# A change to a kernel

A Trainium2 kernel in raw Bass. Each change is traced through the code before it is run; then its result is given, and at the end why.

## The inputs

The reference program's inputs, by name, type and shape:

~~~text
x: float32 [16, 128, 160, 160]
L0_conv_proj_w: float32 [64, 128]
L0_conv_dw1_w3: float32 [64, 1, 3, 3]
L0_conv_dw1_b3: float32 [64]
L0_conv_dw1_w5: float32 [64, 1, 5, 5]
L0_conv_dw1_b5: float32 [64]
L0_conv_dw2_w7: float32 [64, 1, 7, 7]
L0_conv_dw2_b7: float32 [64]
L0_conv_dw2_w9: float32 [64, 1, 9, 9]
L0_conv_dw2_b9: float32 [64]
L0_conv_dw2_w11: float32 [64, 1, 11, 11]
L0_conv_dw2_b11: float32 [64]
L0_conv_att1_w: float32 [2, 64]
L0_conv_att1_b: float32 [2]
L0_conv_att2_w: float32 [3, 64]
L0_conv_att2_b: float32 [3]
L0_conv_sp_w: float32 [2, 2, 7, 7]
L0_conv_sp_b: float32 [2]
~~~

## The kernel

This version passes the check below. Parts that the changes do not touch are left out, as marked.

~~~python
from contextlib import ExitStack
import concourse.bass as bass
from concourse import mybir
ALU = mybir.AluOpType
ACT = mybir.ActivationFunctionType
AX = mybir.AxisListType
F32 = mybir.dt.float32
I32 = mybir.dt.int32
H = W = 160
PIX = H * W
C, C2 = 128, 64
K1 = (3, 5)
K2 = (7, 9, 11)
Q1 = 4
RIN1, ROUT1 = 32, 28
NB1 = 6
T1 = W // Q1
TO1 = T1 + 1
N1 = NB1 * TO1
J1 = 11
WB1 = 8 * RIN1
G = 4
NG = C2 // G
WH = W // 2
FW = 16
NF = WH // FW
NFS = NB1 * NF
XCR = 3
MAPS_AFTER = 8
RR, CC = 6, 10
PB = RR * CC
BR, BK = 9, 6
NPHS = (5, 4)
SL = 270
SLO = 243
TY, TJ = 23, 20
WS2 = 360
SHIFTS = ((0, 0), (-1, 0), (1, 0), (0, 1), (-1, 1), (1, 1))
NT = 27
NU2 = 5
ROWS2 = 18
NU1 = 16
PX1 = 80
SPB = 40
W1B = 5
MEAN_STEPS, ROUTE_STEPS = 17, 30
EARLY = 6
STEPS2 = 9 * NU2
AFTER = {pair: [] for pair in range(C2 // 2)}
for _u, _pair in zip(range(EARLY, NU1), (0, 3, 6, 9, 12, 15, 18, 21, 24, 27)):
    AFTER[_pair].append(("f1", _u))
AFTER[3].insert(0, ("gt", 0))
for _c in range((STEPS2 + 1) // 2):
    AFTER[4 + _c - (_c + 1) // 5].append(("f2", _c))
AFTER_LAST = {pair: [] for pair in range(C2 // 2)}
AFTER_LAST[0] = [("gt", 0), ("f1", 0)]
for _c in range((STEPS2 + 1) // 2):
    AFTER_LAST[1 + _c].append(("f2", _c))
for _u in range(1, NU1):
    AFTER_LAST[2 * _u].append(("f1", _u))
def conv_block(nc, x, proj_w, w1, b1, w2, b2, att1_w, att1_b, att2_w, att2_b, sp_w, sp_b, out):
    B = x.shape[0]
    ctx = ExitStack()
    with ctx:
        def sb(name, shape, dt=F32):
            return ctx.enter_context(nc.sbuf_tensor(name, shape, dt))
        def sem(name):
            return ctx.enter_context(nc.semaphore(name))
        def dram(name, shape, dt=F32):
            return nc.dram_tensor(name, shape, dt).ap()
        pad1_d = dram("pad1_d", (2 * C2 * J1, 64))
        padsp_d = dram("padsp_d", (28, 128))
        band1_d = dram("band1_d", (RIN1, 2, C2, J1 * 32))
        bandsp_d = dram("bandsp_d", (48, 28, 64))
        tab2_d = dram("tab2_d", (3, C2, TJ, TY * CC))
        w2_d = dram("w2_d", (3, 64, C2, WS2))
        bias_d = dram("bias_d", (2, C2))
        nat_d = dram("nat_d", (B, H, W, C2))
        strip_d = dram("strip_d", (3, BK, 54, 30 * C2))
        map1_d = dram("map1_d", (B, 2, 168, W))
        map2_d = dram("map2_d", (B, 2, 168, W))
        gate_d = dram("gate_d", (B, 168, W))
        X = sb("X", [128, NB1, TO1, C2])
        L = sb("L", [128, SL * C2])
# ... lines 85 to 91 stand in the diff
        binf = [RA[:, 2880 + 1080 * q:2880 + 1080 * q + 1080] for q in range(2)]
        xc = [RA[:, 512 * q:512 * q + 512] for q in range(XCR)]
        Mt = RA[0:NT, 1536:3696].rearrange("p (m z) -> p m z", m=2)
        nat1 = RA[:, 1536:2496]
        m1 = RA[:, 3696:4336].rearrange("p (b w) -> p b w", b=4)
        XE = Xf[:, 2624:10144]
        at = [[t[0:PX1, 1280 * q:1280 * q + 1280].rearrange("p (r j c) -> p r j c", r=2, j=10) for q in range(2)] for t in (RA, XE)]
        pr = [[t[0:PX1, 2560 + 1280 * q:2560 + 1280 * q + 1280] for q in range(2)] for t in (RA, XE)]
        xf = [RE[:, 0:ROWS2 * W], RO[:, 0:ROWS2 * W]]
        MM = sb("MM", [128, 1464])
        w1t = [t.rearrange("p (c z) -> p c z", c=2) for t in [RE[:, 2880 + 704 * j:2880 + 704 * j + 704] for j in range(3)]
               + [MM[:, 704 * j:704 * j + 704] for j in range(2)]]
        xa = [[t[:, 800 * q:800 * q + 800] for q in range(3)] for t in (RX[:, 13120:15520], XE[:, 5120:7520])]
        sg = RO[64:64 + SPB, 0:1280].rearrange("p (o n) -> p o n", o=2)
        Gt = RO[0:NT, 0:1080]
        Gp = RO[0:NT, 1080:2232].rearrange("p (f z) -> p f z", f=9)
        Lc = L[:, :].rearrange("p (n c) -> p n c", c=C2)
        ident = sb("ident", [128, 128])
        wsp = sb("wsp", [128, 7, 128])
        minc = sb("minc", [128, 4, W + 6])
        M1 = MM[:, 0:492].rearrange("p (m z) -> p m z", m=2)
        M2 = MM[:, 492:978].rearrange("p (m z) -> p m z", m=2)
        M2a = MM[:, 978:1464].rearrange("p (m z) -> p m z", m=2)
        mask = sb("mask", [32, 18])
        G1 = sb("G1", [PX1, NU1, 2, 10])
        G2s = sb("G2s", [128, SL])
        wn1 = sb("wn1", [C2, 34])
        projt = sb("projt", [C, C2])
        a1t = sb("a1t", [C2, 2])
        a2t = sb("a2t", [C2, 3])
        b1n = sb("b1n", [C2, 2])
        b2n = sb("b2n", [C2, 3])
        attb = sb("attb", [1, 5])
        spbt = sb("spbt", [128, 2])
        bias1 = sb("bias1", [128, C2])
        part = sb("part", [128, NB1, 6])
        stats = sb("stats", [128, 5, 5])
        psx = sb("psx", [C2, 5, 5])
        srow = sb("srow", [C2, 5, 5])
        swin = sb("swin", [C2, 5, 5])
        wmul = sb("wmul", [C2, 25 + 9])
        pooled = sb("pooled", [C2, 3])
        lg = sb("lg", [1, 32])
        idx = sb("idx", [1, 4], I32)
        tab2 = L[0:C2, 0:3 * TJ * TY * CC].rearrange("p (v j y u) -> p v j y u", v=3, j=TJ, y=TY)
        pad2 = L[0:C2, 13800:13800 + 3 * TY * 29].rearrange("p (v y z) -> p v y z", v=3, y=TY)
        pad1 = L[0:C2, 15801:15801 + 2 * J1 * 64].rearrange("p (v j z) -> p v j z", v=2, j=J1)
        padsp = RA[0:1, 0:28 * 128].rearrange("p (r z) -> p r z", z=128)
        btile = RA[0:C2, 3584:3584 + 3 * WS2].rearrange("p (v z) -> p v z", v=3)
        spw = RA[0:1, 4664:4664 + 196]
        wnat = RS[0:C2, 0:285]
        psA = [ctx.enter_context(nc.psum_tensor(f"psA{i}", [128, 512], F32)) for i in range(2)]
        psB = [ctx.enter_context(nc.psum_tensor(f"psB{i}", [128, 512], F32)) for i in range(2)]
        psC = [ctx.enter_context(nc.psum_tensor(f"psC{i}", [128, 512], F32)) for i in range(4)]
        waits_met = sem("waits_met")
        s_wnat = sem("s_wnat")
        s_memset = sem("s_memset")
        s_zeroed = sem("s_zeroed")
        s_pad = sem("s_pad")
        pad1_stored = sem("pad1_stored")
        pads_stored = sem("pads_stored")
        tab2_stored = sem("tab2_stored")
        s_band1 = sem("s_band1")
        s_band = sem("s_band")
        s_tables = sem("s_tables")
        s_wsp = sem("s_wsp")
        s_ones = sem("s_ones")
        pad2_done = sem("pad2_done")
        psum_set = sem("psum_set")
        ident_zero = sem("ident_zero")
        ident_ready = sem("ident_ready")
        x_loaded = [sem(f"x_loaded{i}") for i in range(3)]
        x_zeroed = sem("x_zeroed")
        x_summed = sem("x_summed")
        proj_mm = sem("proj_mm")
        xc_ready = sem("xc_ready")
        turn_mm = sem("turn_mm")
        proj_evac = sem("proj_evac")
        stats_ready = sem("stats_ready")
        stats_mm = sem("stats_mm")
# ... lines 172 to 176 left out
        idx_taken = sem("idx_taken")
        bias_loaded = sem("bias_loaded")
        w1_loaded = [sem(f"w1_loaded{i}") for i in range(W1B)]
        w1_steps = sem("w1_steps")
        w1_ready = sem("w1_ready")
        conv1_mm = sem("conv1_mm")
        conv1_evac = sem("conv1_evac")
        red1_steps = sem("red1_steps")
        nat1_ready = sem("nat1_ready")
        map1_stored = sem("map1_stored")
        att1_stored = sem("att1_stored")
        strip_stored = sem("strip_stored")
        landed = sem("landed")
        w2_loaded = [sem(f"w2_loaded{i}") for i in range(4)]
        w2_doubled = sem("w2_doubled")
        bin_ready = sem("bin_ready")
        conv2_mm = sem("conv2_mm")
        conv2_evac = sem("conv2_evac")
        red2_parts = sem("red2_parts")
        red2_joined = sem("red2_joined")
        red2_steps = sem("red2_steps")
        map2_mm = sem("map2_mm")
        map2_evac = sem("map2_evac")
        map2_stored = sem("map2_stored")
        min_loaded = sem("min_loaded")
        min_steps = sem("min_steps")
        sp_mm = sem("sp_mm")
        sig_done = sem("sig_done")
        gate_sum = sem("gate_sum")
        gate_stored = sem("gate_stored")
        g1_loaded = sem("g1_loaded")
        g2_loaded = sem("g2_loaded")
        g2_spread = sem("g2_spread")
        g2_mm = sem("g2_mm")
        g2_ready = sem("g2_ready")
        att2_gated = sem("att2_gated")
        f2_mm = sem("f2_mm")
        f2_add = sem("f2_add")
        xf_loaded = [sem(f"xf_loaded{i}") for i in range(2)]
        out2_stored = [sem(f"out2_stored{i}") for i in range(2)]
        at_loaded = [sem(f"at_loaded{i}") for i in range(2)]
        xa_loaded = [sem(f"xa_loaded{i}") for i in range(3)]
        pr_ready = sem("pr_ready")
        early_at = [sem(f"early_at{i}") for i in range(2)]
        early_xa = [sem(f"early_xa{i}") for i in range(3)]
        early_stored = [sem(f"early_stored{i}") for i in range(3)]
        f1_mm = sem("f1_mm")
        f1_add = sem("f1_add")
        out1_stored = [sem(f"out1_stored{i}") for i in range(3)]
        X2 = (32 + 32 + 16, 32 + 32)
        NZ = 12
        ST1, SST, LND, MP2 = 16 * 24, 16 * 18, 16 * 24, 16 * 12
        def wait(eng, s, value):
            if isinstance(value, int) and value <= 0:
                return
            eng.wait_ge(s, value)
        def wait_alone(eng, s, value):
            if isinstance(value, int) and value <= 0:
                return
            eng.wait_ge(s, value)
            eng.sem_inc(waits_met)
        def repeat(eng, lo, hi, body, written=0):
            for i in range(lo, min(lo + written, hi)):
                body(i)
            if lo + written < hi:
                with eng.Fori(lo + written, hi) as i:
                    body(i)
        class Turn:
            def __init__(self, s):
                fixed = isinstance(s, int)
                self.s, self.m, self.n, self.k = s, s - 2, s - 3, s - 1
                self.new = not fixed or s < B
                self.two = not fixed or 2 <= s <= B + 1
                self.one = not fixed or 3 <= s <= B + 1
                if fixed and s == B + 1:
                    self.n = B - 1
                self.also = fixed and s == B
                self.after = AFTER_LAST if fixed and s == B + 1 else AFTER
                self.conv2 = not fixed or 1 <= s <= B
                self.next = not fixed or s + 1 < B
# ... lines 257 to 267 stand in the diff
        def view(ap, offset, dims):
            return bass.AP(ap.tensor, ap.offset + offset, [list(ap.ap[0])] + [list(d) for d in dims])
        def wait_x(eng, s, b):
            eng.wait_ge(x_loaded[XBUF[b]], 16 * (XPER[XBUF[b]] * s + XNTH[b]))
        def w1_count(s, pair):
            return 16 * ((7 if pair % W1B < 2 else 6) * s + pair // W1B + 1)
        def begin_of(n):
            return 0 if isinstance(n, int) and n >= B - 2 else EARLY
        def place(n, u):
            return 1 if u < EARLY or (isinstance(n, int) and n >= B - 3) else 0
        def among(lo, hi, ring, q):
            return sum(1 for u in range(lo, hi) if u % ring == q)
        def before(n, ring, q):
            full = 1 if isinstance(n, int) and n == B - 1 else 0
            return among(EARLY, NU1, ring, q) * (n - full) + full * among(0, NU1, ring, q)
        def is_early(n, u):
            return u < begin_of(n)
        def at_wait(eng, n, u):
            q = u % 2
            if is_early(n, u):
                eng.wait_ge(early_at[q], 16 * (among(0, EARLY, 2, q) * n + u // 2 + 1))
            else:
                eng.wait_ge(at_loaded[q], 16 * (before(n, 2, q) + among(begin_of(n), u + 1, 2, q)))
        def xa_wait(eng, n, u):
            q = u % 3
            if is_early(n, u):
                eng.wait_ge(early_xa[q], 32 * (among(0, EARLY, 3, q) * n + u // 3 + 1))
            else:
                eng.wait_ge(xa_loaded[q], 32 * (before(n, 3, q) + among(begin_of(n), u + 1, 3, q)))
        def xf_count(m, u):
            return X2[u % 2] * m + (32 * (u // 2 + 1) if u < 4 else 80)
        def row_groups(r):
            return ((0, 48), (48, 6 if r == 0 else 5))
        block = ctx.enter_context(nc.Block())
        @block.sync
        def _(sp):
            sp.dma_start(xbuf[2][:, :, :], x[0, :, 2 * ROUT1 - 2:2 * ROUT1 + 30, :]).then_inc(x_loaded[2], 16)
            with nc.allow_non_contiguous_dma(reason="small weights, once"):
                o = 0
                for n, w in enumerate((*w1, *w2)):
                    kk = w.shape[2] * w.shape[3]
                    src = w.rearrange("c a h w -> c (a h w)")
                    sp.dma_start(wnat[:, o:o + kk], src).then_inc(s_wnat, 16)
                    if n < 2:
                        sp.dma_start(wn1[:, o:o + kk], src).then_inc(s_wnat, 16)
                    o += kk
                sp.dma_start(spw[:, :], bass.AP(sp_w.tensor, sp_w.offset, [[196, 1], [1, 196]])).then_inc(s_wnat, 16)
                sp.dma_start(projt[:, :], proj_w.rearrange("o c -> c o")).then_inc(s_wnat, 16)
                sp.dma_start(a1t[:, :], att1_w.rearrange("o c -> c o")).then_inc(s_wnat, 16)
                sp.dma_start(a2t[:, :], att2_w.rearrange("o c -> c o")).then_inc(s_wnat, 16)
                for v in range(2):
                    sp.dma_start(b1n[:, v:v + 1], bass.AP(b1[v].tensor, 0, [[1, C2], [1, 1]])).then_inc(s_wnat, 16)
                for v in range(3):
                    sp.dma_start(b2n[:, v:v + 1], bass.AP(b2[v].tensor, 0, [[1, C2], [1, 1]])).then_inc(s_wnat, 16)
                sp.dma_start(attb[:, 0:2], bass.AP(att1_b.tensor, 0, [[2, 1], [1, 2]])).then_inc(s_wnat, 16)
                sp.dma_start(attb[:, 2:5], bass.AP(att2_b.tensor, 0, [[3, 1], [1, 3]])).then_inc(s_wnat, 16)
                sp.dma_start(spbt[:, :], bass.AP(sp_b.tensor, 0, [[0, 128], [1, 2]])).then_inc(s_wnat, 16)
                for v in range(2):
                    sp.dma_start(bias_d[v:v + 1, :], bass.AP(b1[v].tensor, 0, [[C2, 1], [1, C2]])).then_inc(s_wnat, 16)
            def expand(band, pad, rows, n, width, done):
                sp.dma_start(bass.AP(band.tensor, 0, [[width, n], [n * width, rows], [1, width]]),
                             bass.AP(pad.tensor, width - 1, [[2 * width, n], [-1, rows], [1, width]])).then_inc(done, 16)
            sp.wait_ge(pad1_stored, 16)
            expand(band1_d, pad1_d, RIN1, 2 * C2 * J1, 32, s_band1)
            sp.wait_ge(pads_stored, 16 * 5)
            expand(bandsp_d, padsp_d, 48, 28, 64, s_band)
            sp.wait_ge(s_band, 16)
            sp.wait_ge(s_memset, 2)
            for i in range(2):
                sp.dma_start(wsp[64 * i:64 * i + 48, :, :].rearrange("p k (o z) -> p (k o) z", o=2),
                             bandsp_d[:, 14 * i:14 * i + 14, :]).then_inc(s_wsp, 16)
            sp.wait_ge(tab2_stored, 16)
            for v in range(3):
                for rr in range(RR):
                    for dc in range(2):
                        src = bass.AP(tab2_d.tensor, (v * C2 * TJ + CC * dc) * TY * CC + (5 - rr) * CC,
                                      [[TY * CC, CC], [TJ * TY * CC, C2], [1, 180]])
                        sp.dma_start(w2_d[v, CC * rr:CC * rr + CC, :, 180 * dc:180 * dc + 180], src).then_inc(s_tables, 16)
            def store_map2(m):
                for mm in range(2):
# ... lines 348 to 370 left out
            def load_xf(m, u):
                for par in range(2 if u < 4 else 1):
                    n = min(ROWS2, H - 36 * u - 18 * par)
                    sp.dma_start(xf[u % 2][64 * par:64 * par + 64, 0:n * W],
                                 x[m, C2:C, 36 * u + 18 * par:36 * u + 18 * par + n, :].rearrange("c h w -> c (h w)")
                                 ).then_inc(xf_loaded[u % 2], 16)
            def store_xf(m, u):
                sp.wait_ge(f2_add, 45 * m + 9 * (u + 1))
                for par in range(2 if u < 4 else 1):
                    n = min(ROWS2, H - 36 * u - 18 * par)
                    sp.dma_start(out[m, C2:C, 36 * u + 18 * par:36 * u + 18 * par + n, :].rearrange("c h w -> c (h w)"),
                                 xf[u % 2][64 * par:64 * par + 64, 0:n * W]).then_inc(out2_stored[u % 2], 16)
            def load_gate(m):
                wait_alone(sp, gate_sum, m + 1)
                sp.dma_start(gate_d[m, 0:H, :].rearrange("(b i) w -> i b w", i=SPB),
                             sg[:, 0, :].rearrange("p (b w) -> p b w", w=W)).then_inc(gate_stored, 16)
                wait_alone(sp, gate_stored, 16 * (m + 1))
                for cg in range(2):
                    for k in range(3):
                        n = 10 if (cg, k) == (1, 2) else 30
                        src = bass.AP(gate_d.tensor, m * (168 * W) + 90 * cg + 30 * k, [[18 * W, BR], [W, 18], [1, n]])
                        dst = Gt[k:NT:3, 540 * cg:540 * cg + 540].rearrange("p (r j) -> p r j", j=30)[:, :, 0:n]
                        sp.dma_start(dst, src).then_inc(g2_loaded, 16)
            def land(s, bc):
                for p, po, r, lo, hi in ((0, 0, 0, 0, 192), (1, 0, 0, 192, 320), (1, 128, 1, 0, 64), (2, 0, 1, 64, 256)):
                    src = bass.AP(strip_d.tensor, (p * BK + bc) * 54 * 1920 + po, [[192, PB], [6 * 1920, BR], [1, hi - lo]])
                    sp.dma_start(Lc[64 * r:64 * r + PB].rearrange("p (n f) c -> p n (f c)", f=5)[:, BR * bc:BR * bc + BR, lo:hi],
                                 src).then_inc(landed, 16)
            def store_att1(s):
                wait_alone(sp, conv1_evac, 32 * (s + 1))
                for b in range(NB1):
                    n = min(ROUT1, H - ROUT1 * b)
                    for k in range(Q1):
                        t0, j = (1 if k < 2 else 0), (k + 2) % 4
                        dst = bass.AP(nat_d.tensor, s * (PIX * C2) + (ROUT1 * b * W + j) * C2, [[W * C2, n], [Q1 * C2, T1], [1, C2]])
                        sp.dma_start(dst, X[32 * k:32 * k + n, b, t0:t0 + T1, :]).then_inc(att1_stored, 16)
            def load_x2(s):
                sp.dma_start(xsb[2][:, :, :], x[s, :, 2 * ROUT1 - 2:2 * ROUT1 + 30, :]).then_inc(x_loaded[2], 16)
            def early_load_at(m, u):
                sp.dma_start(at[1][u % 2].rearrange("p r j c -> p r (j c)"),
                             bass.AP(nat_d.tensor, m * (PIX * C2) + u * (10 * W * C2), [[10 * C2, PX1], [5 * W * C2, 2], [1, 640]])
                             ).then_inc(early_at[u % 2], 16)
            def early_load_xa(m, u):
                for k in range(2):
                    src = bass.AP(x.tensor, m * (C * PIX) + u * (10 * W) + 5 * W * k, [[PIX, C2], [1, 800]])
                    sp.dma_start(xa[1][u % 3][64 * k:64 * k + 64, :], src).then_inc(early_xa[u % 3], 16)
            def early_store(m, u):
                wait_alone(sp, f1_add, 32 * m + 2 * u + 2)
                for k in range(2):
                    dst = bass.AP(out.tensor, m * (C * PIX) + u * (10 * W) + 5 * W * k, [[PIX, C2], [1, 800]])
                    sp.dma_start(dst, xa[1][u % 3][64 * k:64 * k + 64, :]).then_inc(early_stored[u % 3], 16)
            def begin_early(m):
                for u in range(2):
                    early_load_at(m, u)
                for u in range(3):
                    early_load_xa(m, u)
            def early_pieces(m):
                for u in range(EARLY):
                    if u + 2 < EARLY:
                        wait_alone(sp, pr_ready, 16 * m + u + 1)
                        early_load_at(m, u + 2)
                    early_store(m, u)
                    if u >= 1 and u + 2 < EARLY:
                        q = (u + 2) % 3
                        wait_alone(sp, early_stored[q], 32 * (among(0, EARLY, 3, q) * m + (u - 1) // 3 + 1))
                        early_load_xa(m, u + 2)
            def make_strips(s):
                wait_alone(sp, landed, LND * s)
                if isinstance(s, int) and s == 0:
                    sp.wait_ge(s_zeroed, 16 * NZ)
                for p in range(3):
                    for p0, n in row_groups(p):
                        d0 = p * BK * 54 * 1920 + p0 * 1920
                        f0 = s * (PIX * C2) + (p + 3 * p0) * W * C2
                        for do, fo, strips, run in ((54 * 1920, 15 * C2, 4, 1920), (15 * C2, 0, 1, 960), (5 * 54 * 1920, 135 * C2, 1, 1600)):
                            mid = [[54 * 1920, strips]] if strips > 1 else []
                            mid2 = [[1920, strips]] if strips > 1 else []
                            sp.dma_start(bass.AP(strip_d.tensor, d0 + do, [[1920, n]] + mid + [[1, run]]),
                                         bass.AP(nat_d.tensor, f0 + fo, [[3 * W * C2, n]] + mid2 + [[1, run]])).then_inc(strip_stored, 16)
            def load_g1(m):
                wait_alone(sp, pr_ready, 16 * m)
                sp.dma_start(G1[:, :, :, :].rearrange("p u r j -> p (u r) j"),
                             bass.AP(gate_d.tensor, m * (168 * W), [[10, PX1], [800, 32], [1, 10]])).then_inc(g1_loaded, 16)
            def turn(t):
                s, m = t.s, t.m
# ... lines 456 to 463 stand in the diff
                        load_g1(m)
                    if t.conv2:
                        wait_alone(sp, strip_stored, SST * s)
                    for u in range(NU2):
                        store_xf(m, u)
                        if t.conv2:
                            land(s - 1, u)
                        if u < 3:
                            wait_alone(sp, out2_stored[u % 2], xf_count(m, u))
                            load_xf(m, u + 2)
                    if t.conv2:
                        land(s - 1, 5)
                elif t.conv2:
                    sp.wait_ge(s_ones, 1)
                    wait_alone(sp, strip_stored, SST * s)
                    for bc in range(BK):
                        land(s - 1, bc)
                if t.new:
                    store_att1(s)
                if t.two and (t.new or t.conv2):
                    load_g1(m)
                if t.new:
                    wait_alone(sp, att1_stored, ST1 * (s + 1))
                    wait_alone(sp, red1_steps, s + 1)
                    if t.early:
                        begin_early(m)
                    if t.next:
                        load_x2(s + 1)
                    if t.early:
                        early_pieces(m)
                    make_strips(s)
            samples(sp, turn)
            for q in range(2):
                sp.wait_ge(out2_stored[q], X2[q] * B)
            sp.wait_ge(s_tables, 16 * 36)
            sp.wait_ge(g1_loaded, 16 * B)
            for q in range(3):
                sp.wait_ge(early_stored[q], 32 * among(0, EARLY, 3, q) * (B - 2))
        @block.gpsimd
        def _(pool):
# ... lines 504 to 510 stand in the diff
            nc.gpsimd.memset(G2s[:, :], 1.0).then_inc(s_memset, 1)
            pool.wait_ge(ident_zero, 1)
            nc.gpsimd.affine_select(ident[:, :], ident[:, :], [[-1, 128]], ALU.not_equal, 1.0, base=0,
                                    channel_multiplier=1).then_inc(ident_ready, 1)
            pool.wait_ge(s_memset, 2)
            nc.gpsimd.affine_select(mask[:, 16:18], mask[:, 16:18], [[0, 2]], ALU.is_ge, 0.0, base=23,
                                    channel_multiplier=-1).then_inc(s_memset, 1)
            pool.wait_ge(s_memset, 3)
            pool.wait_ge(ident_ready, 1)
# ... lines 520 to 531 stand in the diff
                    wait_alone(pool, proj_mm, NF * (NB1 * s + done))
            def load_x(s, b):
                free_x(s, b)
                lo, hi = max(0, ROUT1 * b - 2), min(H, ROUT1 * b + 30)
                i0 = lo - (ROUT1 * b - 2)
                pool.dma_start(xsb[b][:, i0:i0 + hi - lo, :], x[s, :, lo:hi, :]).then_inc(x_loaded[XBUF[b]], 16)
            def zero_rows(s, b):
                free_x(s, b)
                rows = slice(0, 2) if b == 0 else slice(H - (ROUT1 * b - 2), RIN1)
                nc.gpsimd.memset(xsb[b][:, rows, :], 0.0).then_inc(x_zeroed, 1)
                wait_alone(pool, x_zeroed, 2 * s + (1 if b == 0 else 2))
            load_x(0, 0)
            load_x(0, 1)
            def zero(dst, parts, times, n):
                pool.dma_start(dst, view(minc[0:parts, :, :], 0, [[0, times], [1, n]])).then_inc(s_zeroed, 16)
            sd = strip_d.tensor
            for half in range(2):
                zero(bass.AP(sd, 480 * half, [[1920, 54], [BK * 54 * 1920, 3], [1, 480]]), 54, 3, 480)
            zero(bass.AP(sd, 5 * 54 * 1920 + 1600, [[1920, 54], [BK * 54 * 1920, 3], [1, 320]]), 54, 3, 320)
            for p in range(1, 3):
                zero(bass.AP(sd, ((p * BK + 1) * 54 + 53) * 1920, [[54 * 1920, 4], [480, 4], [1, 480]]), 4, 4, 480)
            zero(bass.AP(sd, (BK * 54 + 53) * 1920 + 960, [[BK * 54 * 1920, 2], [480, 2], [1, 480]]), 2, 2, 480)
            zero(bass.AP(sd, ((BK + 5) * 54 + 53) * 1920, [[BK * 54 * 1920, 2], [400, 4], [1, 400]]), 2, 4, 400)
            for md in (map1_d, map2_d):
                zero(bass.AP(md.tensor, 0, [[168 * W, 2 * B], [240, 2], [1, 240]]), 2 * B, 2, 240)
                zero(bass.AP(md.tensor, 163 * W, [[168 * W, 2 * B], [400, 2], [1, 400]]), 2 * B, 2, 400)
            zero(bass.AP(gate_d.tensor, 160 * W, [[168 * W, B], [640, 2], [1, 640]]), B, 2, 640)
            def set_ones():
                pool.wait_ge(tab2_stored, 16)
                nc.gpsimd.memset(L[:, :], 1.0).then_inc(s_ones, 1)
                pool.wait_ge(s_ones, 1)
            def double_w2(k, h, j):
                wait_alone(pool, w2_loaded[j], 16 * (k * 8 + h + 1))
                nc.gpsimd.tensor_copy(w2t[j][64:128, :, :], w2t[j][0:64, :, :]).then_inc(w2_doubled, 1)
            def store_map1(s):
                wait_alone(pool, nat1_ready, s + 1)
                for m in range(2):
                    v = nat1[64 + 32 * m:64 + 32 * m + 28, :].rearrange("p (b w) -> p b w", w=W)
                    d = map1_d[s, m, 3:3 + 140, :].rearrange("(b i) w -> i b w", i=ROUT1)
                    pool.dma_start(d, v[:, 0:5, :]).then_inc(map1_stored, 16)
                    pool.dma_start(map1_d[s, m, 143:163, :], v[0:20, 5, :]).then_inc(map1_stored, 16)
            def load_at(n, u):
                pool.dma_start(at[place(n, u)][u % 2].rearrange("p r j c -> p r (j c)"),
                               bass.AP(nat_d.tensor, n * (PIX * C2) + u * (10 * W * C2), [[10 * C2, PX1], [5 * W * C2, 2], [1, 640]])
                               ).then_inc(at_loaded[u % 2], 16)
            def load_xa(n, u):
                for k in range(2):
                    src = bass.AP(x.tensor, n * (C * PIX) + u * (10 * W) + 5 * W * k, [[PIX, C2], [1, 800]])
                    pool.dma_start(xa[place(n, u)][u % 3][64 * k:64 * k + 64, :], src).then_inc(xa_loaded[u % 3], 16)
            def store_xa(n, u):
                wait_alone(pool, f1_add, 32 * n + 2 * u + 2)
                for k in range(2):
                    dst = bass.AP(out.tensor, n * (C * PIX) + u * (10 * W) + 5 * W * k, [[PIX, C2], [1, 800]])
                    pool.dma_start(dst, xa[place(n, u)][u % 3][64 * k:64 * k + 64, :]).then_inc(out1_stored[u % 3], 16)
            def begin1(t, n):
                s, m, u0 = t.s, t.m, begin_of(n)
                wait_alone(pool, f1_mm, 32 * n + 2 * u0)
                if place(n, u0):
                    pool.wait_ge(att1_stored, ST1 * B)
                    pool.wait_ge(red1_steps, B)
                    for q in range(3):
                        pool.wait_ge(early_stored[q], 32 * among(0, EARLY, 3, q) * (B - 2))
                else:
                    wait_alone(pool, map1_stored, 64 * s)
                    wait_alone(pool, turn_mm, NFS * (s + 1))
                    wait_alone(pool, x_summed, NB1 * (s + 1))
                    wait_alone(pool, min_steps, 3 * (m + 1))
                for u in range(u0, u0 + 2):
                    load_at(n, u)
                for u in range(u0, u0 + 2):
                    wait_alone(pool, out1_stored[u % 3], 32 * before(n, 3, u % 3))
                    load_xa(n, u)
            def piece1(n, u):
                if u < NU1 - 2:
                    wait_alone(pool, pr_ready, 16 * n + u + 1)
                    load_at(n, u + 2)
                    q = (u + 2) % 3
                    wait_alone(pool, out1_stored[q], 32 * (before(n, 3, q) + among(begin_of(n), u + 2, 3, q)))
                    load_xa(n, u + 2)
                store_xa(n, u)
            def turn(t):
                s, n, k = t.s, t.n, t.k
                if t.new:
                    for b in range(3, NB1):
                        if b == NB1 - 1:
                            zero_rows(s, b)
                        load_x(s, b)
                if isinstance(s, int) and s == 0:
                    set_ones()
                if t.one:
                    begin1(t, n)
                    for u in range(begin_of(n), NU1):
# ... lines 624 to 636 stand in the diff
                        piece1(n + 1, g)
                        if g < NG - 2:
                            for p in range(2):
                                double_w2(k, (g + 2) // 2, 2 * (g % 2) + p)
                elif t.conv2:
                    def pairs(h):
                        for j in range(4):
                            double_w2(k, h, j)
                    repeat(pool, 1, 8, pairs)
                if t.conv2:
                    wait_alone(pool, w2_doubled, 32 * (k + 1))
                if t.new:
                    store_map1(s)
            samples(pool, turn)
            for q in range(3):
                pool.wait_ge(out1_stored[q], 32 * (before(B - 1, 3, q) + among(0, NU1, 3, q)))
            pool.wait_ge(map1_stored, 64 * B)
            pool.wait_ge(s_zeroed, 16 * NZ)
        @block.scalar
        def _(act):
            act.wait_ge(s_pad, 1)
            act.dma_start(pad1_d.rearrange("(v c j) z -> c v (j z)", v=2, c=C2),
                          pad1.rearrange("p v j z -> p v (j z)")).then_inc(pad1_stored, 16)
            act.wait_ge(s_pad, 3)
            act.dma_start(padsp_d.rearrange("(a r) z -> a r z", a=1), padsp).then_inc(pads_stored, 16)
            for r in range(PB, 64):
                act.dma_start(w2_d[:, r, :, :].rearrange("v c z -> c v z"), btile).then_inc(pads_stored, 16)
            act.wait_ge(s_pad, 4)
            act.dma_start(tab2_d.rearrange("v c j z -> c v (j z)"), tab2.rearrange("p v j y u -> p v (j y u)")).then_inc(tab2_stored, 16)
            def drain(s, f, n):
                act.wait_ge(proj_mm, n + 1)
                wait(act, turn_mm, n - XCR + 1)
                nc.scalar.activation(xc[f % XCR], psA[f % 2][:, :], ACT.Identity).then_inc(xc_ready, 1)
            def evac_proj(s, f, n):
                b, k = divmod(f, NF)
                act.wait_ge(turn_mm, n + 1)
                dst = X[:, b, 0:T1, :].rearrange("p (v t) c -> p t v c", v=2)[:, 4 * k:4 * k + 4, :, :]
                nc.scalar.activation(dst, psB[f % 2][:, :].rearrange("p (t v c) -> p t v c", t=4, v=2),
                                     ACT.Identity).then_inc(proj_evac, 1)
            def project(s):
                n0 = NFS * s
                if isinstance(s, int) and s == 0:
                    act.wait_ge(pads_stored, 16 * 5)
                drain(s, 0, n0)
                wait_alone(act, red1_steps, s)
                wait_alone(act, att1_stored, ST1 * s)
                for f in range(1, NFS):
                    if f == NF + 1:
                        for q in range(3):
                            wait_alone(act, early_stored[q], 32 * among(0, EARLY, 3, q) * (s - 2))
                    if f == 4 * NF + 1:
                        wait_alone(act, x_summed, NB1 * s + 3)
                    drain(s, f, n0 + f)
                    evac_proj(s, f - 1, n0 + f - 1)
                evac_proj(s, NFS - 1, n0 + NFS - 1)
            def load_w1(pair, v1):
                act.dma_start(w1t[pair % W1B][0:32, :, :].rearrange("p c z -> p (c z)"),
                              band1_d[:, v1, 2 * pair:2 * pair + 2, :].rearrange("p c z -> p (c z)")).then_inc(w1_loaded[pair % W1B], 16)
            def widen_w1(s, pair):
                t = w1t[pair % W1B]
                wait_alone(act, w1_loaded[pair % W1B], w1_count(s, pair))
                nc.scalar.activation(t[32:64, :, 32:352], t[0:32, :, 0:320], ACT.Identity).then_inc(w1_steps, 1)
            def double_w1(s, pair):
                t = w1t[pair % W1B]
                wait_alone(act, w1_steps, 32 * s + pair + 1)
                nc.scalar.activation(t[64:128, :, 96:352], t[0:64, :, 32:288], ACT.Identity).then_inc(w1_ready, 1)
            def evac_conv1(s, pair):
                for ch in range(2):
                    c = 2 * pair + ch
                    ins = nc.scalar.activation(X[:, :, :, c:c + 1].rearrange("p b t c -> p (b t c)"),
                                               psA[pair % 2][:, ch * N1:(ch + 1) * N1], ACT.Identity, bias=bias1[:, c:c + 1])
                ins.then_inc(conv1_evac, 1)
            def sigmoids(m):
                wait_alone(act, out2_stored[1], X2[1] * m)
                wait_alone(act, x_summed, NB1 * min(m + 3, B) if isinstance(m, int) else NB1 * (m + 3))
                for hf in range(2):
                    act.wait_ge(sp_mm, 2 * m + hf + 1)
                    for o in range(2):
                        ins = nc.scalar.activation(sg[:, o, 320 * hf:320 * hf + 320], psB[hf][64 * o:64 * o + SPB, 0:320],
                                                   ACT.Sigmoid, bias=spbt[64 * o:64 * o + SPB, o:o + 1])
# ... lines 717 to 732 left out
            def turn(t):
                s, m, n, k = t.s, t.m, t.n, t.k
                if t.new:
# ... lines 736 to 738 left out
                if t.new:
# ... lines 740 to 753 left out
                for g in range(NG):
                    if t.new:
                        for pair in (2 * g, 2 * g + 1):
                            wait_alone(act, conv1_mm, s * 32 + pair + 1)
# ... lines 758 to 764 left out
                    if g == NG - 2 and t.conv2:
# ... lines 766 to 772 left out
                        last = 2 if t.new else 1
# ... lines 774 to 794 left out
        def _(pe):
            pe.wait_ge(s_wnat, 16 * 21)
            def project(s, b, k):
                n = (s * NB1 + b) * NF + k
                if k == 0:
                    wait_x(pe, s, b)
                    if b == 0 or b == NB1 - 1:
                        pe.wait_ge(x_zeroed, 2 * s + (1 if b == 0 else 2))
# ... lines 803 to 807 left out
                ins.then_inc(proj_mm, 1)
            def turn_x(s, b, k):
                f = b * NF + k
# ... lines 811 to 826 left out
            def project_all(t):
# ... lines 828 to 831 left out
                fills = [(b, k) for b in range(NB1) for k in range(NF)]
# ... lines 833 to 856 left out
            def conv1(s, pair):
# ... lines 858 to 867 left out
                ins.then_inc(conv1_mm, 1)
# ... lines 869 to 905 left out
            def conv2(k, g, q, h):
                wait_alone(pe, bin_ready, 16 * k + g + 1)
                src = binf[q].rearrange("p (c f k b) -> p c f k b", c=G, f=5, k=BK)
                for p in range(2):
                    wait_alone(pe, w2_doubled, 32 * k + 4 * h + 2 * q + p + 1)
# ... lines 911 to 926 left out
            def turn(t):
                s, m, n, k = t.s, t.m, t.n, t.k
                if t.new:
# ... lines 930 to 942 left out
                for pair in range(C2 // 2):
                    if t.new:
# ... lines 945 to 963 left out
                if t.conv2:
# ... lines 965 to 975 left out
                    elif t.early:
# ... lines 977 to 989 left out
        def _(dve):
# ... lines 991 to 1024 left out
            def take_x(s, b):
                wait_x(dve, s, b)
                own = slice(2, 2 + (ROUT1 if b < NB1 - 1 else H - ROUT1 * (NB1 - 1)))
                xs = xsb[b]
                if b == 0 or b == NB1 - 1:
                    dve.wait_ge(x_zeroed, 2 * s + (1 if b == 0 else 2))
# ... lines 1031 to 1036 left out
                nc.vector.tensor_reduce(part[:, b, 0:1], xs[:, own, :], AX.XY, ALU.add).then_inc(x_summed, 1)
            def stats_total(s):
                dve.wait_ge(x_summed, NB1 * (s + 1))
# ... lines 1040 to 1100 left out
            def spread1(s):
                dve.wait_ge(red1_steps, s + 1)
                wait_alone(dve, map1_stored, 64 * s)
                for m in range(2):
                    a = M1[:, m, :].rearrange("p (b t) -> p b t", t=TO1)
                    d = nat1[64 + 32 * m:64 + 32 * m + ROUT1, :].rearrange("p (b t k) -> p b t k", b=NB1, k=Q1)
# ... lines 1107 to 1215 left out
            def turn(t):
# ... lines 1217 to 1219 left out
                if t.new:
                    for b in range(2, NB1 - 1):
# ... lines 1222 to 1224 left out
                if t.new:
                    take_x(s, NB1 - 1)
# ... lines 1227 to 1231 left out
                if t.one and (t.new or t.conv2):
# ... lines 1233 to 1235 left out
                for pair in range(C2 // 2):
                    for what, u in t.after[pair]:
# ... lines 1238 to 1241 left out
                        if what != "f1" and t.two:
                            if what == "gt":
# ... lines 1244 to 1246 left out
                                if not t.new and not t.conv2:
# ... lines 1248 to 1253 left out
                if t.new:
                    reduce1(s)
                if t.next:
# ... lines 1257 to 1269 left out
                elif t.early:
# ... lines 1271 to 1285 left out
                elif t.conv2:
# ... lines 1287 to 1289 left out
                if t.new:
# ... lines 1291 to 1318 left out
~~~

## The check

Each version is built for the chip and then run in the instruction-level simulator with its race detector on. The run must end, and the outputs must be finite and agree with the reference within bounds. A version can fail by a data race, a semaphore race, a deadlock, NaN or inf, wrong values, a read of memory that it has not written, or a refusal by the build. The simulator fills memory that was never written with NaN and refuses most reads of bytes that still belong to an earlier tile.

## Change 1, to the kernel above

~~~diff
--- before.py
+++ after.py
@@ -85,7 +85,7 @@
         RX = sb("RX", [128, 15680])
         RA, RE, RO, RS = RX[:, 0:5120], RX[:, 5120:10240], RX[:, 10240:15360], RX[:, 15360:15680]
         Xf = X[:, :, :, :].rearrange("p b t c -> p (b t c)")
-        xbuf = [t.rearrange("p (i w) -> p i w", w=W) for t in (RE, RO, Xf[:, 10496:15616])]
+        xbuf = [t.rearrange("p (i w) -> p i w", w=W) for t in (RO, RE, Xf[:, 10496:15616])]
         XBUF, XNTH, XPER = (0, 1, 2, 0, 1, 0), (1, 1, 1, 2, 2, 3), (3, 2, 1)
         xsb = [xbuf[q] for q in XBUF]
         w2t = [RA[:, 720 * j:720 * j + 720].rearrange("p (c z) -> p c z", c=2) for j in range(4)]
@@ -257,11 +257,7 @@
                 self.first = 1 if fixed and s <= 1 else 0
                 self.early = self.two and self.new
         def samples(eng, body):
-            for s in range(4):
-                body(Turn(s))
-            with eng.Fori(4, B - 1) as s:
-                body(Turn(s))
-            for s in range(B - 1, B + 2):
+            for s in range(B + 2):
                 body(Turn(s))
         def neg_step(ap, count):
             return bass.AP(ap.tensor, ap.offset, [list(ap.ap[0]), [-1, count]])
@@ -456,8 +452,11 @@
                 if t.two:
                     store_map2(m)
                     load_maps(m)
+                    if t.new:
+                        wait_alone(sp, x_summed, NB1 * s + NB1 - 1)
+                        wait_alone(sp, proj_mm, NF * (NB1 * s + NB1 - 1))
+                    load_xf(m, 0)
                     load_gate(m)
-                    load_xf(m, 0)
                     wait_alone(sp, g2_mm, m + 1)
                     load_xf(m, 1)
                     if not t.new and not t.conv2:
@@ -504,7 +503,7 @@
             nc.gpsimd.memset(L[0:C2, 13800:17280], 0.0)
             nc.gpsimd.memset(RA[0:C2, 0:4664], 0.0).then_inc(s_memset, 1)
             nc.gpsimd.memset(minc[:, :, :], 0.0)
-            nc.gpsimd.memset(RE[:, 0:2 * W], 0.0).then_inc(x_zeroed, 1)
+            nc.gpsimd.memset(RO[:, 0:2 * W], 0.0).then_inc(x_zeroed, 1)
             nc.gpsimd.memset(ident[:, :], 0.0).then_inc(ident_zero, 1)
             nc.gpsimd.memset(wsp[:, :, :], 0.0)
             nc.gpsimd.memset(mask[:, :], 1.0)
@@ -520,12 +519,12 @@
             pool.wait_ge(x_zeroed, 1)
             def free_x(s, b):
                 if b == 0:
-                    wait_alone(pool, conv1_mm, 32 * s)
-                    wait_alone(pool, out2_stored[0], X2[0] * (s - 2))
-                elif b == 1:
                     wait_alone(pool, out2_stored[1], X2[1] * (s - 2))
                     for q in range(3):
                         wait_alone(pool, out1_stored[q], 32 * before(s - 3, 3, q))
+                elif b == 1:
+                    wait_alone(pool, conv1_mm, 32 * s)
+                    wait_alone(pool, out2_stored[0], X2[0] * (s - 2))
                 else:
                     done = {3: 1, 4: 2, 5: 4}[b]
                     wait_alone(pool, x_summed, NB1 * s + done)
@@ -624,13 +623,14 @@
                         piece1(n, u)
                 if t.also:
                     begin1(t, n + 1)
+                if t.next:
+                    wait_alone(pool, w2_doubled, 32 * k)
+                    zero_rows(s + 1, 0)
+                    load_x(s + 1, 0)
                 if t.conv2:
                     for j in range(4):
                         double_w2(k, 0, j)
-                    wait_alone(pool, w2_doubled, 32 * k + 4)
                 if t.next:
-                    zero_rows(s + 1, 0)
-                    load_x(s + 1, 0)
                     load_x(s + 1, 1)
                 if t.also:
                     for g in range(NG):
~~~

### Trace

1. Hunks in diff order.
 - (a) `xbuf`: entries 0 and 1 swap. Blocks b=0,3,5 now live in RO and b=1,4 in RE; b=2 stays in the tail of X.
 - (b) `samples`: the `Fori(4, B - 1)` goes; every turn is unrolled with a Python integer `s`.
 - (c) sync turn: `load_xf(m, 0)` (RE[0:2880]) moves ahead of `load_gate(m)`, behind new waits on `x_summed` and `proj_mm` when `t.new`.
 - (d) setup memset of the two top rows: RE to RO, still incrementing `x_zeroed`.
 - (e) `free_x`: the wait lists of b=0 and b=1 swap.
 - (f) gpsimd turn: a wait on `w2_doubled` at 32*k is added, and `zero_rows(s+1,0)`, `load_x(s+1,0)` move ahead of the four `double_w2(k, 0, j)`. The wait at 32*k+4 goes; `load_x(s+1,1)` stays behind the doubling.

2. Hunk (a), sizes. A block is 32 rows by 160 = 5120 floats, and RE and RO are each 5120, so shapes hold. Block 0 loads rows 2..31 and the memset fills rows 0..1 = columns 0:320. With (d), that memset writes RO, and `pool.wait_ge(x_zeroed, 1)` precedes `load_x(0, 0)`. `wnat` is in RS, `padsp`, `btile` and `spw` are in RA, so no printed setup tile shares RE or RO. Setup is consistent.

3. Hunk (b). Could integer values change a count? `wait` skips values of at most 0, and `before`, `begin_of`, `place` branch only for n near B. The middle turns that were symbolic took the non-special branches; the unrolled integers s=4..B-2 give n=s-3 of at most B-5, which also avoids n >= B-3. `self.first` and `self.early` follow the same way. Counts agree; only code size grows.

4. Hunk (c). What did RE hold before `load_xf(m,0)` in turn s? Blocks 1 and 4 of sample s. Block 4 is the fifth block, so its sum completes at `x_summed` = 6s+5 and its matmuls at `proj_mm` = NF*(6s+5). The added waits use exactly these: at s=2 they are 17 and 85 (NF = 80/16 = 5). The previous `xf[0]` content, sample m-1, was stored before block 1 could be loaded: `free_x(s,1)` waits `out2_stored[0]` at X2[0]*(s-2). This load closes. In turns without `t.new` no x block is arriving in RE, and the loop's `load_xf(m, u+2)` waits its own store.

5. RO under (a): `sigmoids(m)` writes `sg` = RO[64:104, 0:1280], which now shares with block 5 of sample s. It waits `x_summed` at NB1*(m+3) = 6(s+1), so the DVE read is finished. Whether PE's projection of block 5 is finished turns on the order of `sigmoids` against `project` on scalar and of the sp matmuls on PE; those lines (736-753, 828-856, 930-942) are left out. Nothing is concluded here.

6. Hunks (e) and (f), steady state first. Turn s=5 runs `zero_rows(6, 0)`, whose `free_x(6,0)` waits `out2_stored[1]` at X2[1]*4 = 256 and `out1_stored` for samples up to n=2. The 256 needs both xf[1] pieces of sample m=3, which are loaded by `load_xf(3,1)` and `load_xf(3,3)` in turn 5, after `g2_mm`, which comes after the gate of turn 5, which itself follows `x_summed` = 36. So RO has passed through the gate and xf after block 5 of sample 5, and the sum of that block is finished. The wait on `out2_stored` therefore carries the release of block 5, apart from the PE question of step 5.

7. Could (f) deadlock there? The pool now waits for f2 of m before doubling weights of k=s-1. The `f2` steps sit in `AFTER` at pairs 4..22 of the pair loop (c=22 gives 4+22-4=22), and on PE the conv2 section begins at `if t.conv2:` after that loop. `store_xf` waits only `f2_add`, and `land` in between has no wait of its own. No printed wait of f2 depends on `w2_doubled`, so no cycle is visible.

8. First trips, same hunks. Turn s=0 on gpsimd: `load_x(0,3)`, `load_x(0,4)`, `zero_rows(0,5)`, `load_x(0,5)`, then `set_ones()`, then `t.one` and `t.also` are false, then `if t.next:`.
 - `wait_alone(pool, w2_doubled, 32 * k)` with k=-1 gives -32: skipped.
 - `zero_rows(1, 0)` calls `free_x(1, 0)`. Its first wait is X2[1]*(1-2) = -64: skipped. Then `before(-2, 3, q)`: full=0, a positive count times -2, negative: all three skipped.
 - `nc.gpsimd.memset(xsb[0][:, 0:2, :], 0.0)` then writes RO[:, 0:320].

9. What does RO[:, 0:320] hold at that point? Block 5 of sample 0: `XBUF[5]` = 0, so `xsb[5]` is also RO. lo = 138, hi = 160, i0 = 0, so `load_x(0,5)` writes rows 0..21, RO[:, 0:3520]. The DMA was issued by the pool just before, and its `x_loaded[0]` increment is waited by PE and DVE only (`wait_x`). Does anything make the pool wait for it?
 - `set_ones` waits `tab2_stored` at 16 and `s_ones` at 1. `tab2_stored` follows `s_pad` and the table store, not x block 5.
 - `zero_rows(0,5)` waited `x_summed` 4 and `proj_mm` 20, both before block 5 was loaded.
 Nothing closes it. The memset overlaps the DMA write, and also the reads of block 5 by `project(0, 5, k)` on PE; no wait follows `x_summed` = 6 or `proj_mm` = 30. The Trainium skill's page "DMA: Bandwidth & Descriptors" gives the completion semaphore as the only ordering an author has, so issue order from the pool gives none.

10. Why did the earlier form hold? Block 0 was in RE with `wait_alone(pool, conv1_mm, 32 * s)`, there 32*(s+1-0) for the next sample: at turn 0 the value is 32, reached after the whole projection. `load_x(1,1)` into RO had only the skipped waits but stood behind it in pool program order. The swap moves the conv1 wait to b=1, and the b=0 access now comes first.

11. Further turns. Turn 1: `free_x(2,0)` waits X2[1]*0 = 0, skipped, and `before(-1)` negative, skipped; `w2_doubled` at 0, skipped. The same hole recurs with block 5 of sample 1. Turn 2 has the first positive value, X2[1]*1 = 64.

12. Second effect at turn 0: `load_x(1,0)` increments `x_loaded[0]` while `load_x(0,5)` may be in flight. PE and DVE wait 16*(0+3) = 48 for block 5, and partial increments of the later DMA could help meet that. This is a semaphore race too, but it comes after the memset, and `zero_rows` waits for that memset (`x_zeroed` = 3) before the load is issued.

13. Weighing. Steps 8 and 9 leave an unordered write to RO[:, 0:320] against a DMA write and PE's reads on every schedule, in the first turn. The `x_loaded[0]` confusion follows it, and wrong values would be only a consequence. The gate overlap of step 5 is undecided and not reached until turn 2. The forecast is a data race on RO reported by the race detector.

Verdict before the run: it fails with a data race (chance of passing: 3 in 100).

### Result

The version failed with a data race.

~~~text
RaceCondition: Single-core race (core 0)
WRITE(RX) without proper synchronization with prior op WRITE(RX) that updates x_loaded0 to 48, but this WRITE only waited on x_loaded0 >= 32. The prior op is SDMA packets on SWDGE queue 0 (qPoolDynamic) engines 0,1,2,3,4,5,6,7,8,9,10,11,12,13,14,15 (#16 on engine 0).
Prior Instruction I-3384 :  PL DMACopy out=[dt.float32@RX_set+10240:[[15680, 128], [1, 3520]]] in=[dt.float32@in_x_dram_set+22080:[[25600, 128], [1, 3520]]] queue=qPoolDynamic mode=Copy oob_is_err=True cce_op=AluOpType.bypass single_packet=False ant_dge_precooked=False  update:S[x_loaded0]+=16
Current Instruction I-3388 :  PL Memset wait:S[s_ones]>=1 out=[dt.float32@RX_set+10240:[[15680, 128], [1, 320]]] mode=Const constant=0  update:S[x_zeroed]++1
~~~

## Trying a fix

Steps 8, 9 and 11 found this: the current Memset I-3388 writes RX from column 10240, RO's rows 0 and 1, having waited on x_loaded0 >= 32, while DMACopy I-3384, block 5, brings it to 48. `free_x(s, 0)` must wait for block 5's sum and projection.

~~~diff
--- before.py
+++ after.py
@@ -520,4 +520,6 @@
             def free_x(s, b):
                 if b == 0:
+                    wait_alone(pool, x_summed, NB1 * s)
+                    wait_alone(pool, proj_mm, NFS * s)
                     wait_alone(pool, out2_stored[1], X2[1] * (s - 2))
                     for q in range(3):
~~~

For block 0 of sample 1 the counts are 6 and 30, the last sum and projection of sample 0; both readers waited for `x_loaded[0]` at 48, so the DMA is covered too, and the next increment follows those waits. The waits come before the doubling of weights, but `begin1` already needs the whole projection there, so a cycle is unlikely. The left-out order of `sigmoids` and `project` over RO remains the main risk. Chance of passing: 77 in 100.

The patched version passed the check.

The run confirms that the two waits remove the race; the patched version was not run on a chip. The patch cures the fault. "`begin1` already needs the whole projection there" holds only from turn 3, where `t.one` is set; there both waits add no order. In turns 0 and 1 they give the missing order; in turn 2 `out2_stored[1]` at 64 already comes after the gate, which follows the sum of block 5. Turn 0 doubles no weights, and in turns 1 and 2 the first tile that is doubled, `w2t[0]`, lies in RA on columns of `xc`, which the projection uses, so the doubling has to follow the projection in any case. The waits could stand before `zero_rows(s + 1, 0)` too.

## Why change 1 failed

A refill must be ordered after the previous load of the same bytes and after its readers; a wait whose target is zero or less orders nothing. The code gives the order, and the Trainium skill's page "DMA: Bandwidth & Descriptors" gives the completion semaphore as the ordering available. Before the change `conv1_mm` at 32 guarded this refill. A chip could give wrong values, depending on timing.

The trace in hindsight. The forecast of a data race was right, and steps 8 and 9 decided it. The shared increments of step 12 are gone in the patched version, because the sum and projection it waits for follow the readers' own wait for 48.

Step 5 left the PE order of the gate open on left-out lines; in the patched version the simulator finds nothing there. The run settles step 7's deadlock question the same way. Step 10 names only the projection as covered by `conv1_mm`. That it also covers the sum of block 5, likely through the statistics, rests on left-out lines.

To carry over. When two rotating buffers trade places, list the last users of the new buffer in the previous sample and evaluate each release wait for the first turns. A target of zero or less is skipped, and a wait that protected a later load only by queue order is lost when that load moves first.
